# A change to a kernel

A Trainium2 kernel in raw Bass. Each change is traced through the code before it is run; then its result is given, and at the end why.

## The inputs

From the reference program:

~~~python
kernel_name = 'mk_adaln_ffn_d1_seqx_r4_35b4e8'
~~~

The reference program's inputs, by name, type and shape:

~~~text
x: float32 [128, 64, 1024]
cond_128: float32 [128, 128]
L0_cond_W0: float32 [128, 128]
L0_cond_b0: float32 [128]
L0_cond_W1: float32 [128, 128]
L0_cond_b1: float32 [128]
L0_cond_W2: float32 [128, 8]
L0_cond_b2: float32 [8]
L0_cond_weight: float32 [8, 64, 64, 1]
L0_cond_bias_k: float32 [8, 64]
L0_ffn_W_base: float32 [1024, 1024]
L0_ffn_b_base: float32 [1024]
L0_ffn_W_router: float32 [8, 1024]
L0_ffn_A: float32 [8, 16, 1024]
L0_ffn_B: float32 [8, 1024, 16]
~~~

## The kernel

This version passes the check below. Parts that the changes do not touch are left out, as marked.

~~~python
from contextlib import ExitStack
import numpy as np
import concourse.bass as bass
from concourse import mybir
ALU = mybir.AluOpType
ACT = mybir.ActivationFunctionType
F32 = mybir.dt.float32
F32R = mybir.dt.float32r
U32 = mybir.dt.uint32
AX_X = mybir.AxisListType.X
P = 128
BATCH, CH, D = 128, 64, 1024
HID = 128
KERNELS = 8
EXPERTS, RANK = 8, 16
ER = EXPERTS * RANK
PAIR = P // CH
TILES = BATCH // PAIR
UNITS = TILES // 2
BANK = 512
AR = ER + EXPERTS
WIDE = AR + D
HALF = WIDE // 2
PART = HALF // 2
CHUNKS = 4
XBLOCK = CHUNKS * P
WBLOCK = CHUNKS * HALF
CUTS = (0, 384, 772, WIDE)
PIECES = 3
LORA_SCALE = 2.0
ROUTE_STEPS = 9
B11, B21, T1, B22, T2, T4, T3 = range(7)
B12 = T4
PRODUCTS, FIRST_PRODUCTS, FIRST_SPLITS = 7, 8, 4
AT = {"A11": 1, "A12": 2, "S2": 3, "S1": 4, "S3": 5, "S4": 6, "A22": 7}
FIRST_PRODUCT = {("A11", B11): 1, ("A21", B11): 2, ("A12", B21): 3, ("A22", B21): 4, ("A11", B12): 5,
                 ("A21", B12): 6, ("A12", B22): 7, ("A22", B22): 8}
FIRST_SPLIT = {"A11": 1, "A21": 2, "A12": 3, "A22": 4}
FIRST_SLOT = {"A11": 0, "A12": 1, "A21": 2, "A22": 3}
WEIGHT = {"A11": B11, "A12": B21, "S2": T2, "S1": T1, "S3": T3, "S4": B22, "A22": T4}
SLOT = {"A11": 0, "A12": 1, "S2": 2, "S1": 3, "S3": 0, "S4": 1, "A22": 2}
SLOTS = 4
RAW = {"A11": 0, "A12": 1, "A21": 2, "A22": 3, "S2": 0, "S4": 1, "S3": 2}
SUM_AT = {"S1": 1, "S3": 2, "S2": 3, "S4": 4}
SMALL = {}
# ... lines 46 to 50 left out
SMALL_COLS = _at
KEEP_COLS = P + 2 * EXPERTS
GROUPS, GROUP_ROWS = 4, 32
GROUP_COLS = CH * CH // GROUPS
MIX_COLS = GROUP_COLS + P
O_BANK, T_BANK = 4, 7
def accumulators(u):
    return (0, 2) if u % 2 == 0 else (2, 0)
def out_columns(piece):
    first = max(CUTS[piece], AR)
    return slice(first - AR, CUTS[piece + 1] - AR), slice(first - CUTS[piece], CUTS[piece + 1] - CUTS[piece])
def build(nc, x, xT, small, keep, mix_w, wide, b_base, bT, out):
# ... lines 63 to 66 left out
    agg_w_dram = nc.dram_tensor("agg_w_rows", (BATCH * CH, CH), F32, kind="Internal").ap()
    agg_w_pairs = agg_w_dram.rearrange("(t p) o -> t p o", p=P)
    with ExitStack() as ctx:
        def sb(name, shape, dt=F32):
            return ctx.enter_context(nc.sbuf_tensor(name, shape, dt))
        def sem(name):
            return ctx.enter_context(nc.semaphore(name))
# ... lines 74 to 78 left out
        ones_r = sb("ones_r", [P, P], F32R)
# ... lines 80 to 100 left out
        with ExitStack() as start_ctx:
            def start_sb(name, shape, dt=F32):
                return start_ctx.enter_context(nc.sbuf_tensor(name, shape, dt))
# ... lines 104 to 107 left out
            small_sb = start_sb("small_sb", [P, SMALL_COLS])
            ones = start_sb("ones", [P, P])
# ... lines 110 to 121 left out
        b_hi = sb("b_hi", [P, D], F32R)
        b_lo = sb("b_lo", [P, D], F32R)
# ... lines 124 to 130 left out
        ps = ctx.enter_context(nc.psum_tensor("ps", [P, 8, BANK], F32))
        hwT = ps[:, T_BANK, 0:P]
        small_in = sem("small_in")
        keep_in = sem("keep_in")
        mix_w_in = sem("mix_w_in")
        b11_in = [sem("b11_in0"), sem("b11_in1")]
        b12_in = sem("b12_in")
        b21_in = sem("b21_in")
        b22_in = sem("b22_in")
        bT_in = sem("bT_in")
        bias_out_in = sem("bias_out_in")
        zeroed = sem("zeroed")
        ones_done = sem("ones_done")
# ... lines 144 to 155 left out
        w_lo_done = sem("w_lo_done")
        t_made = sem("t_made")
        b_hi_done = sem("b_hi_done")
        b_lo_done = sem("b_lo_done")
# ... lines 160 to 162 left out
        first_xT_in = [sem("first_xT_in0"), sem("first_xT_in1")]
# ... lines 164 to 168 left out
        x_lo_done = sem("x_lo_done")
# ... lines 170 to 172 left out
        product_mm = sem("product_mm")
# ... lines 174 to 176 left out
        z11_summed = sem("z11_summed")
# ... lines 178 to 197 left out
        SPLIT_AT = {"B11": 2, "B21": 3, "B12": 4, "T1": 5, "B22": 6, "T2": 7, "T3": 8, "T4": 9}
        B11_CHUNKS = [slice(0, 2), slice(2, 4)]
        T_AT = {"T1": 1, "T2": 2, "T4": 3, "T3": 4}
        def weight_parts(w):
            return (t3_hi, t3_lo) if w == T3 else (w_hi[:, w, :, :], w_lo[:, w, :, :])
        def chunked(stage):
            return stage.rearrange("p (j n) -> p j n", n=HALF)
        b11_stage = t_stage = chunked(w_stage[:, 0, :])
        b2_stage = t4_stage = chunked(w_stage[:, 1, :])
        b12_stage = chunked(b12_sb[:])
        b22_stage = chunked(b22_sb[:])
        bT_stage = x_sb[:, 1, :]
        def tile_no(u, side):
            return u * 2 + side
        def products(u, name):
            return u * PRODUCTS + (FIRST_PRODUCTS - PRODUCTS + AT[name])
        def splits(u, name):
            return u * PRODUCTS + (FIRST_SPLITS - PRODUCTS + AT[name])
        def sums(u, name):
            return u * 4 + (SUM_AT[name] - 4)
        def raw(name):
            return s1_sb[:] if name == "S1" else xT_sb[:, RAW[name], :]
        def halves(z):
            return z[:, 0:HALF].rearrange("p (k n) -> p k n", k=2), z[:, HALF:WIDE].rearrange("p (k n) -> p k n", k=2)
        z_hi_left, z_hi_right = halves(z_hi)
        z_lo_left, z_lo_right = halves(z_lo)
        def acc(first):
            return ps[:, first:first + 2, 0:PART]
        def columns(k):
            return slice(CUTS[k], CUTS[k + 1])
        def width(k):
            return CUTS[k + 1] - CUTS[k]
        def units(eng, unit):
            for u in (1, 2):
                unit(u, u, False, u == 1)
            with eng.Fori(0, (UNITS - 4) // 2) as turn:
                for i in range(2):
                    unit(turn * 2 + (3 + i), 1 + i, False)
            unit(UNITS - 1, 1, True)
        LAST = UNITS - 1
        block = ctx.enter_context(nc.Block())
        @block.sync
        def _(sp):
            def load_mix(u, side):
                pair = agg_w_pairs[tile_no(u, side)]
                for par in range(PAIR):
                    blk = slice(par * CH, (par + 1) * CH)
                    sp.dma_start(mix[blk, side, blk], pair[blk, :]).then_inc(mix_in[side], 16)
            def load_first_mix(side):
                for par in range(PAIR):
                    b, blk = side * PAIR + par, slice(par * CH, (par + 1) * CH)
                    sp.dma_start(mix[blk, side, blk], agg_w[b:b + 1, :].rearrange("b (i o) -> b i o", i=CH)
                                 ).then_inc(mix_in[side], 16)
            def load_xT(u):
                sp.dma_start(xT_sb[:].rearrange("p b n -> p (b n)"), xT_units[u]).then_inc(xT_in, 16)
            def store(u, side):
                sp.wait_ge(out_done, tile_no(u, side) + 1)
                sp.dma_start(out_tiles[tile_no(u, side)], x_sb[:, side, :]).then_inc(stored[side], 16)
            sp.dma_start(small_sb[:], small).then_inc(small_in, 16)
            sp.dma_start(xT_sb[:, 0, :], xT_units[0][:, 0:XBLOCK]).then_inc(first_xT_in[0], 16)
            for h, js in enumerate(B11_CHUNKS):
                cols = slice(js.start * HALF, js.stop * HALF)
                sp.dma_start(w_stage[:, 0, cols], wide_blocks[0][:, cols]).then_inc(b11_in[h], 16)
            sp.dma_start(keep_sb[:], keep).then_inc(keep_in, 16)
            sp.dma_start(xT_sb[:, 1:4, :].rearrange("p b n -> p (b n)"), xT_units[0][:, XBLOCK:]
                         ).then_inc(first_xT_in[1], 16)
            sp.dma_start(w_stage[:, 1, :], wide_blocks[2]).then_inc(b21_in, 16)
            for r in range(GROUPS):
                rows = slice(r * GROUP_ROWS, r * GROUP_ROWS + KERNELS)
                sp.dma_start(mix_w_sb[rows, :], mix_w[r * KERNELS:(r + 1) * KERNELS, :]).then_inc(mix_w_in, 16)
            sp.dma_start(b12_sb[:], wide_blocks[1]).then_inc(b12_in, 16)
            sp.dma_start(b22_sb[:], wide_blocks[3]).then_inc(b22_in, 16)
            sp.wait_ge(x_lo_done, FIRST_SPLITS)
            load_xT(1)
            sp.wait_ge(zeroed, 2)
            for n in range(2):
                sp.wait_ge(agg_done[n], 4)
            load_first_mix(0)
            load_first_mix(1)
            sp.dma_start(agg_w_dram.rearrange("(b i) o -> b (i o)", b=BATCH), agg_w[:]).then_inc(agg_w_out, 16)
            sp.dma_start(bias_out[:], b_base.partition_broadcast(P)).then_inc(bias_out_in, 16)
            for side in range(2):
                sp.wait_ge(mix_in[side], 16 * PAIR)
            sp.wait_ge(agg_w_out, 16)
            sp.dma_start(bT_stage, bT).then_inc(bT_in, 16)
            sp.wait_ge(mix_lo_done, 2)
            load_mix(1, 0)
            load_mix(1, 1)
            def unit(u, par, last, first=False):
                store(u - 1, 0)
                if not last:
                    sp.wait_ge(mix_lo_done, tile_no(u, 0) + 1)
                    load_mix(u + 1, 0)
                    sp.wait_ge(x_lo_done, splits(u, "A22"))
                    load_xT(u + 1)
                store(u - 1, 1)
                if not last:
                    sp.wait_ge(mix_lo_done, tile_no(u, 1) + 1)
                    load_mix(u + 1, 1)
            units(sp, unit)
            for side in range(2):
                store(LAST, side)
            for side in range(2):
                sp.wait_ge(stored[side], UNITS * 16)
        @block.tensor
        def _(pe):
            def block_part(bank, s, w, part, start, chunks=slice(0, CHUNKS)):
                dst, cols = ps[:, bank + part, 0:PART], slice(part * PART, (part + 1) * PART)
                high, low = weight_parts(w)
                for c in range(chunks.start, chunks.stop):
                    rows, last = slice(c * P, (c + 1) * P), c == CHUNKS - 1
                    first = start and c == 0
                    nc.tensor.matmul(dst, x_hi[:, s, rows], high[:, c, cols], start=first, stop=False,
                                     skip_group_check=True)
                    nc.tensor.matmul(dst, x_hi[:, s, rows], low[:, c, cols], start=False, stop=False,
                                     skip_group_check=True)
                    mm = nc.tensor.matmul(dst, x_lo[:, s, rows], high[:, c, cols], start=False, stop=last,
                                          skip_group_check=True)
                return mm
            def first_product(bank, name, w, start):
                for part in range(2):
                    mm = block_part(bank, FIRST_SLOT[name], w, part, start)
                mm.then_inc(product_mm, 1)
            def product_part(bank, name, part, start):
                return block_part(bank, SLOT[name], WEIGHT[name], part, start)
            def product(bank, name, start):
                for part in range(2):
                    mm = product_part(bank, name, part, start)
                mm.then_inc(product_mm, 1)
            def column_sums(bank, w, start=False, stop=False):
                high, low = weight_parts(w)
                for part in range(2):
                    dst, cols = ps[:, bank + part, 0:PART], slice(part * PART, (part + 1) * PART)
                    for c in range(CHUNKS):
                        nc.tensor.matmul(dst, ones_r[:], high[:, c, cols], start=start and c == 0, stop=False)
                        mm = nc.tensor.matmul(dst, ones_r[:], low[:, c, cols], start=False,
                                              stop=stop and c == CHUNKS - 1)
                if stop:
                    mm.then_inc(col_mm, 1)
            def mixed(side, k):
                dst = ps[:, O_BANK + k, 0:width(k)]
                nc.tensor.matmul(dst, mix_hi[:, side, :], z_hi[:, columns(k)], start=True, stop=False)
                nc.tensor.matmul(dst, mix_lo[:, side, :], z_hi[:, columns(k)], start=False, stop=False)
                return nc.tensor.matmul(dst, mix_hi[:, side, :], z_lo[:, columns(k)], start=False, stop=True)
            def mix_upper(u):
                pe.wait_ge(mix_lo_done, tile_no(u, 0) + 1)
                pe.wait_ge(z11_lo_done, u + 1)
                mixed(0, 0).then_inc(ar_mm, 1)
                pe.wait_ge(z12_lo_done, u + 1)
                mixed(0, 1)
                mixed(0, 2).then_inc(mixed_mm, 1)
            def mix_lower(u):
                pe.wait_ge(mix_lo_done, tile_no(u, 1) + 1)
                pe.wait_ge(z22_lo_done, u + 1)
                pe.wait_ge(out_done, tile_no(u, 0) + 1)
                mixed(1, 0).then_inc(ar_mm, 1)
                mixed(1, 1)
                mixed(1, 2).then_inc(mixed_mm, 1)
            def expert_part(stat, mov):
                for k in range(PIECES):
                    res, at = out_columns(k)
                    mm = nc.tensor.matmul(ps[:, O_BANK + k, at], stat[:], mov[:, res], start=False, stop=True,
                                          skip_group_check=True)
                return mm
            def experts(u, side):
                pe.wait_ge(hwT_hi_done, tile_no(u, side) + 1)
                expert_part(hwT_hi, b_hi)
                expert_part(hwT_hi, b_lo)
                pe.wait_ge(hwT_lo_done, tile_no(u, side) + 1)
                expert_part(hwT_lo, b_hi).then_inc(out_mm, 1)
            def transpose_hw(u, side):
                pe.wait_ge(hw_done, tile_no(u, side) + 1)
                nc.tensor.transpose(hwT, hw[:], ident).then_inc(hwT_mm, 1)
            def chain(dst, stat, mov, done):
                nc.tensor.matmul(dst, stat, mov, start=True, stop=True).then_inc(done, 1)
            def aggregate(half):
                for r in range(GROUPS):
                    rows = slice(r * GROUP_ROWS, r * GROUP_ROWS + KERNELS)
                    chain(ps[:, O_BANK + r, :], attT[rows, :], mix_w_sb[rows, half * BANK:(half + 1) * BANK], agg_mm)
            pe.wait_ge(small_in, 16)
            chain(ps[:, 4, 0:BATCH], small_sb[:, SMALL["w0"]], small_sb[:, SMALL["condT"]], cond_mm)
            pe.wait_ge(gelu_done, 1)
            chain(ps[:, 5, 0:BATCH], small_sb[:, SMALL["w1"]], h1T[:], cond_mm)
            pe.wait_ge(gelu_done, 2)
            chain(ps[:, 4, 0:KERNELS], h2T[:], small_sb[:, SMALL["w2"]], cond_mm)
            a, b = accumulators(0)
            pe.wait_ge(x_lo_done, FIRST_SPLIT["A11"])
            for h, js in enumerate(B11_CHUNKS):
                pe.wait_ge(w_lo_done, h + 1)
                for part in range(2):
                    mm = block_part(b, FIRST_SLOT["A11"], B11, part, True, js)
            mm.then_inc(product_mm, 1)
            pe.wait_ge(keep_in, 16)
            pe.wait_ge(att_step, 4)
            nc.tensor.transpose(ps[:, 5, 0:BATCH], att[:], ident).then_inc(cond_mm, 1)
            pe.wait_ge(x_lo_done, FIRST_SPLIT["A21"])
            first_product(a, "A21", B11, True)
            pe.wait_ge(mix_w_in, 16 * GROUPS)
            pe.wait_ge(attT_done, 1)
            aggregate(0)
            pe.wait_ge(x_lo_done, FIRST_SPLIT["A12"])
            pe.wait_ge(w_lo_done, SPLIT_AT["B21"])
            first_product(b, "A12", B21, False)
            for n in range(2):
                pe.wait_ge(agg_done[n], 2)
            aggregate(1)
            pe.wait_ge(x_lo_done, FIRST_SPLIT["A22"])
            first_product(a, "A22", B21, False)
            pe.wait_ge(ones_done, 1)
            for n in range(2):
                pe.wait_ge(agg_done[n], 4)
            chain(ps[:, O_BANK, 0:BATCH], mix_w_sb[0:KERNELS, GROUP_COLS:MIX_COLS], attT[0:KERNELS, :], agg_b_mm)
            column_sums(O_BANK + 2, B11, start=True)
            column_sums(O_BANK + 2, B21, stop=True)
            pe.wait_ge(w_lo_done, SPLIT_AT["B12"])
            pe.wait_ge(z11_summed, 1)
            first_product(b, "A11", B12, True)
            pe.wait_ge(agg_b_done, 2)
            first_product(O_BANK, "A21", B12, True)
            pe.wait_ge(col_sum_done, 1)
            column_sums(O_BANK + 2, B12, start=True)
            pe.wait_ge(w_lo_done, SPLIT_AT["B22"])
            first_product(b, "A12", B22, False)
            first_product(O_BANK, "A22", B22, False)
            column_sums(O_BANK + 2, B22, stop=True)
            pe.wait_ge(z22_summed, 1)
            pe.wait_ge(col_sum_done, 2)
            mix_upper(0)
            def unit(u, par, last, first=False):
                a, b = accumulators(par)
                pe.wait_ge(z12_summed, u)
                pe.wait_ge(x_lo_done, splits(u, "A11"))
                product(a, "A11", True)
                pe.wait_ge(z21_lo_done, u)
                pe.wait_ge(x_lo_done, splits(u, "A12"))
                product_part(b, "A12", 0, True)
                transpose_hw(u - 1, 0)
                product_part(b, "A12", 1, True).then_inc(product_mm, 1)
                if first:
                    pe.wait_ge(b_lo_done, 1)
                experts(u - 1, 0)
                pe.wait_ge(p1_saved, u)
                if first:
                    pe.wait_ge(w_lo_done, SPLIT_AT["T2"])
                pe.wait_ge(x_lo_done, splits(u, "S2"))
                product(a, "S2", False)
                mix_lower(u - 1)
                pe.wait_ge(z11_summed, u + 1)
                pe.wait_ge(x_lo_done, splits(u, "S1"))
                product(b, "S1", True)
                pe.wait_ge(u2_saved, u)
                if first:
                    pe.wait_ge(w_lo_done, SPLIT_AT["T3"])
                pe.wait_ge(x_lo_done, splits(u, "S3"))
                product_part(a, "S3", 0, False)
                transpose_hw(u - 1, 1)
                product_part(a, "S3", 1, False).then_inc(product_mm, 1)
                experts(u - 1, 1)
                pe.wait_ge(p5_saved, u)
                pe.wait_ge(x_lo_done, splits(u, "S4"))
                product(b, "S4", False)
                pe.wait_ge(z22_summed, u + 1)
                if first:
                    pe.wait_ge(w_lo_done, SPLIT_AT["T4"])
                pe.wait_ge(x_lo_done, splits(u, "A22"))
                product(a, "A22", False)
                pe.wait_ge(out_done, tile_no(u - 1, 1) + 1)
                mix_upper(u)
# ... lines 466 to 473 left out
        def _(act):
            def x_high(name):
                nc.scalar.copy(x_hi[:, SLOT[name], :], raw(name)).then_inc(x_hi_done, 1)
            def mix_high(u, side):
                act.wait_ge(mix_in[side], u * (16 * PAIR) + 16 * PAIR)
                nc.scalar.copy(mix_hi[:, side, :], mix[:, side, :]).then_inc(mix_hi_done, 1)
            def gate(u, side):
                act.wait_ge(routed, tile_no(u, side) * ROUTE_STEPS + 4)
                nc.scalar.activation(ratio[:], top_gap[:], ACT.Exp).then_inc(ratio_done, 1)
            def hwT_high(u, side):
                act.wait_ge(hwT_mm, tile_no(u, side) + 1)
                nc.scalar.copy(hwT_hi[:], hwT).then_inc(hwT_hi_done, 1)
            def save(dst, first, done):
                nc.scalar.copy(dst[:], acc(first)).then_inc(done, 1)
            def z11_high(u):
                act.wait_ge(z11_summed, u + 1)
                nc.scalar.copy(z_hi_left, sum1[:]).then_inc(z11_hi_done, 1)
            def z12_high(u):
                act.wait_ge(z12_summed, u + 1)
                nc.scalar.copy(z_hi_right, sum2[:]).then_inc(z12_hi_done, 1)
            def z21_high(u, a):
                act.wait_ge(mixed_mm, tile_no(u, 0) + 1)
                act.wait_ge(product_mm, u * PRODUCTS + FIRST_PRODUCTS)
                nc.scalar.copy(z_hi_left, acc(a)).then_inc(z21_hi_done, 1)
            def z22_high(u):
                act.wait_ge(z22_summed, u + 1)
                nc.scalar.copy(z_hi_right, sum3[:]).then_inc(z22_hi_done, 1)
            def first_x_high(name):
                nc.scalar.copy(x_hi[:, FIRST_SLOT[name], :], xT_sb[:, RAW[name], :]).then_inc(x_hi_done, 1)
            def split_weight(n, stage, js=slice(0, CHUNKS)):
                nc.scalar.copy(weight_parts(n)[0][:, js, :], stage[:, js, :]).then_inc(w_hi_done, 1)
            def aggregated(half):
                for r in range(2, GROUPS):
                    act.wait_ge(agg_mm, half * GROUPS + r + 1)
                    at = r * GROUP_COLS + half * BANK
                    nc.scalar.copy(agg_w[:, at:at + BANK], ps[:, O_BANK + r, :]).then_inc(agg_done[1], 1)
            def column_sum(half):
                act.wait_ge(col_mm, half + 1)
                cols = col_sum[:, half * HALF:(half + 1) * HALF].rearrange("p (k n) -> p k n", k=2)
                nc.scalar.copy(cols, acc(O_BANK + 2)).then_inc(col_sum_done, 1)
            act.wait_ge(small_in, 16)
            act.wait_ge(cond_mm, 1)
            nc.scalar.activation(h1T[:], ps[:, 4, 0:BATCH], ACT.Gelu,
                                 bias=small_sb[:, SMALL["b0"]]).then_inc(gelu_done, 1)
            act.wait_ge(cond_mm, 2)
            nc.scalar.activation(h2T[:], ps[:, 5, 0:BATCH], ACT.Gelu,
                                 bias=small_sb[:, SMALL["b1"]]).then_inc(gelu_done, 1)
            act.wait_ge(first_xT_in[0], 16)
            first_x_high("A11")
            act.wait_ge(b11_in[0], 16)
            split_weight(B11, b11_stage, B11_CHUNKS[0])
            act.wait_ge(att_step, 2)
            nc.scalar.activation(score_exp[:], score[:], ACT.Exp, bias=neg_max[:, 0:1],
                                 accum_out=exp_sum[:, 0:1]).then_inc(score_exped, 1)
            act.wait_ge(b11_in[1], 16)
            split_weight(B11, b11_stage, B11_CHUNKS[1])
            act.wait_ge(first_xT_in[1], 16)
            first_x_high("A21")
            act.wait_ge(cond_mm, 4)
            nc.scalar.copy(attT[:], ps[:, 5, 0:BATCH]).then_inc(attT_done, 1)
            act.wait_ge(b21_in, 16)
            split_weight(B21, b2_stage)
            first_x_high("A12")
            first_x_high("A22")
            aggregated(0)
            act.wait_ge(zeroed, 2)
            nc.scalar.copy(ones_r[:], ones[:]).then_inc(ones_done, 1)
            act.wait_ge(b12_in, 16)
            split_weight(B12, b12_stage)
            aggregated(1)
            a, b = accumulators(0)
            act.wait_ge(product_mm, FIRST_PRODUCT["A12", B21])
            save(sum1, b, z11_summed)
            act.wait_ge(t_made, T_AT["T1"])
            split_weight(T1, t_stage)
            act.wait_ge(b22_in, 16)
            split_weight(B22, b22_stage)
            z11_high(0)
            column_sum(0)
            for side in range(2):
                mix_high(0, side)
            act.wait_ge(t_made, T_AT["T2"])
            split_weight(T2, t_stage)
            act.wait_ge(xT_in, 16)
            act.wait_ge(product_mm, FIRST_PRODUCT["A11", B12])
            x_high("A11")
            act.wait_ge(product_mm, FIRST_PRODUCT["A12", B22])
            save(sum2, b, z12_summed)
            z12_high(0)
            x_high("A12")
            act.wait_ge(product_mm, FIRST_PRODUCT["A22", B22])
            save(sum3, O_BANK, z22_summed)
            column_sum(1)
            act.wait_ge(t_made, T_AT["T3"])
            split_weight(T3, t_stage)
            act.wait_ge(bT_in, 16)
            nc.scalar.copy(b_hi[:], bT_stage).then_inc(b_hi_done, 1)
            split_weight(T4, t4_stage)
            def unit(u, par, last, first=False):
                a, b = accumulators(par)
                z21_high(u - 1, b)
                act.wait_ge(s_made, sums(u, "S2"))
                x_high("S2")
                x_high("S1")
                z22_high(u - 1)
                gate(u - 1, 0)
                mix_high(u, 0)
                act.wait_ge(product_mm, products(u, "A11"))
                save(sum1, a, p1_saved)
                x_high("S3")
                hwT_high(u - 1, 0)
                act.wait_ge(s_made, sums(u, "S4"))
                act.wait_ge(product_mm, products(u, "A12"))
                x_high("S4")
                act.wait_ge(product_mm, products(u, "S2"))
                save(sum2, a, u2_saved)
                x_high("A22")
                act.wait_ge(mixed_mm, tile_no(u - 1, 1) + 1)
                mix_high(u, 1)
                gate(u - 1, 1)
                act.wait_ge(product_mm, products(u, "S1"))
                save(sum3, b, p5_saved)
                hwT_high(u - 1, 1)
                z11_high(u)
                if not last:
                    act.wait_ge(xT_in, u * 16 + 16)
                    act.wait_ge(product_mm, products(u, "S3"))
                    x_high("A11")
                z12_high(u)
                if not last:
                    act.wait_ge(product_mm, products(u, "S4"))
                    x_high("A12")
            units(act, unit)
            z21_high(LAST, accumulators(LAST)[0])
            z22_high(LAST)
            gate(LAST, 0)
# ... lines 610 to 613 left out
        def _(pool):
            nc.gpsimd.memset(ones[:], 1.0).then_inc(zeroed, 1)
            nc.gpsimd.memset(mix[:], 0.0).then_inc(zeroed, 1)
            def mix_low(u, side):
                pool.wait_ge(mix_hi_done, tile_no(u, side) + 1)
                nc.gpsimd.tensor_tensor(mix_lo[:, side, :], mix[:, side, :], mix_hi[:, side, :].bitcast(F32),
                                        ALU.subtract).then_inc(mix_lo_done, 1)
            def add_x(u, side):
                t = tile_no(u, side)
                pool.wait_ge(biased, t + 1)
                pool.dma_start(x_sb[:, side, :], x_tiles[t], accum_op=ALU.add).then_inc(x_in[side], 16)
# ... lines 625 to 627 left out
            add_x(0, 1)
            def unit(u, par, last, first=False):
                mix_low(u, 0)
                mix_low(u, 1)
                add_x(u, 0)
                add_x(u, 1)
            units(pool, unit)
        @block.vector
        def _(dve):
            def x_low(u, name):
                dve.wait_ge(x_hi_done, splits(u, name))
                nc.vector.tensor_tensor(x_lo[:, SLOT[name], :], raw(name), x_hi[:, SLOT[name], :].bitcast(F32),
                                        ALU.subtract).then_inc(x_lo_done, 1)
            def make_s1(u):
                nc.vector.tensor_tensor(raw("S1"), raw("A21"), raw("A22"), ALU.add).then_inc(s_made, 1)
            def make_s3(u):
                dve.wait_ge(s_made, sums(u, "S1"))
                nc.vector.tensor_tensor(raw("S3"), raw("A11"), raw("A21"), ALU.subtract).then_inc(s_made, 1)
            def make_s2(u):
                dve.wait_ge(s_made, sums(u, "S3"))
                nc.vector.tensor_tensor(raw("S2"), raw("S1"), raw("A11"), ALU.subtract).then_inc(s_made, 1)
            def make_s4(u):
                dve.wait_ge(s_made, sums(u, "S2"))
                nc.vector.tensor_tensor(raw("S4"), raw("A12"), raw("S2"), ALU.subtract).then_inc(s_made, 1)
            def add_acc(dst, first, done):
                nc.vector.tensor_tensor(dst[:], acc(first), dst[:], ALU.add).then_inc(done, 1)
            def z11_low(u):
                dve.wait_ge(z11_hi_done, u + 1)
                nc.vector.tensor_tensor(z_lo_left, sum1[:], z_hi_left.bitcast(F32), ALU.subtract
                                        ).then_inc(z11_lo_done, 1)
            def z12_low(u):
                dve.wait_ge(z12_hi_done, u + 1)
                nc.vector.tensor_tensor(z_lo_right, sum2[:], z_hi_right.bitcast(F32), ALU.subtract
                                        ).then_inc(z12_lo_done, 1)
            def z21_low(u, a):
                dve.wait_ge(z21_hi_done, u + 1)
                nc.vector.tensor_tensor(z_lo_left, acc(a), z_hi_left.bitcast(F32), ALU.subtract
                                        ).then_inc(z21_lo_done, 1)
            def z22_low(u):
                dve.wait_ge(z22_hi_done, u + 1)
                nc.vector.tensor_tensor(z_lo_right, sum3[:], z_hi_right.bitcast(F32), ALU.subtract
                                        ).then_inc(z22_lo_done, 1)
            def route(u, side):
                t = tile_no(u, side)
                step = t * ROUTE_STEPS
                dve.wait_ge(ar_mm, t + 1)
                logits, lora = slice(ER, AR), slice(0, ER)
                nc.vector.scalar_tensor_tensor(ar[:, logits], col_sum[:, logits], agg_b[:, bass.ds(t, 1)],
                                               ps[:, O_BANK, logits], ALU.mult, ALU.add).then_inc(routed, 1)
                dve.wait_ge(routed, step + 1)
                nc.vector.scalar_tensor_tensor(ar[:, lora], col_sum[:, lora], agg_b[:, bass.ds(t, 1)],
                                               ps[:, O_BANK, lora], ALU.mult, ALU.add).then_inc(routed, 1)
                nc.vector.max(top_val[:], ar[:, logits]).then_inc(routed, 1)
                dve.wait_ge(routed, step + 3)
                nc.vector.tensor_tensor(top_gap[:], top_val[:, 1:2], top_val[:, 0:1],
                                        ALU.subtract).then_inc(routed, 1)
                nc.vector.max_index(top_idx[:], top_val[:], ar[:, logits]).then_inc(routed, 1)
                dve.wait_ge(routed, step + 5)
                nc.vector.tensor_tensor(picked[:], expert_no,
                                        top_idx[:, 0:2].unsqueeze(2).to_broadcast([P, 2, EXPERTS]),
                                        ALU.is_equal).then_inc(routed, 1)
                dve.wait_ge(ratio_done, t + 1)
                nc.vector.tensor_scalar(scaled_sum[:], ratio[:], 1.0 / LORA_SCALE, 1.0 / LORA_SCALE,
                                        ALU.mult, ALU.add).then_inc(routed, 1)
                dve.wait_ge(routed, step + 6)
                nc.vector.scalar_tensor_tensor(expert_w[:], picked[:, 1, :], ratio[:, 0:1], picked[:, 0, :],
                                               ALU.mult, ALU.add).then_inc(routed, 1)
                dve.wait_ge(routed, step + 7)
                nc.vector.reciprocal(first_w[:], scaled_sum[:]).then_inc(routed, 1)
                dve.wait_ge(routed, step + 9)
                nc.vector.scalar_tensor_tensor(
                    hw[:].rearrange("p (e r) -> p e r", e=EXPERTS),
                    ar[:, lora].rearrange("p (e r) -> p e r", e=EXPERTS), first_w[:, 0:1],
                    expert_w[:].unsqueeze(2).to_broadcast([P, EXPERTS, RANK]), ALU.mult, ALU.mult).then_inc(hw_done, 1)
            def hwT_low(u, side):
                dve.wait_ge(hwT_hi_done, tile_no(u, side) + 1)
                nc.vector.tensor_tensor(hwT_lo[:], hwT, hwT_hi[:].bitcast(F32), ALU.subtract).then_inc(hwT_lo_done, 1)
            def result(u, side):
                t = tile_no(u, side)
                dve.wait_ge(x_in[side], u * 16 + 16)
                dve.wait_ge(out_mm, t + 1)
                res, at = out_columns(0)
                nc.vector.tensor_tensor(x_sb[:, side, res], ps[:, O_BANK, at], x_sb[:, side, res], ALU.add)
                rest = x_sb[:, side, res.stop:D].rearrange("p (k n) -> p k n", k=2)
                nc.vector.tensor_tensor(rest, ps[:, O_BANK + 1:O_BANK + 3, out_columns(1)[1]], rest,
                                        ALU.add).then_inc(out_done, 1)
            def put_biases(u, side):
                nc.vector.scalar_tensor_tensor(x_sb[:, side, :], col_sum[:, AR:WIDE],
                                               agg_b[:, bass.ds(tile_no(u, side), 1)], bias_out[:], ALU.mult, ALU.add
                                               ).then_inc(biased, 1)
            def split_weight(n, at, stage, js=slice(0, CHUNKS)):
                dve.wait_ge(w_hi_done, at)
                high, low = weight_parts(n)
                nc.vector.tensor_tensor(low[:, js, :], stage[:, js, :], high[:, js, :].bitcast(F32),
                                        ALU.subtract).then_inc(w_lo_done, 1)
            def first_x_low(name):
                dve.wait_ge(x_hi_done, FIRST_SPLIT[name])
                nc.vector.tensor_tensor(x_lo[:, FIRST_SLOT[name], :], xT_sb[:, RAW[name], :],
                                        x_hi[:, FIRST_SLOT[name], :].bitcast(F32), ALU.subtract).then_inc(x_lo_done, 1)
            def make_t(dst, left, right):
                nc.vector.tensor_tensor(dst, left, right, ALU.subtract).then_inc(t_made, 1)
            def aggregated(half):
                for r in range(2):
                    dve.wait_ge(agg_mm, half * GROUPS + r + 1)
                    at = r * GROUP_COLS + half * BANK
                    nc.vector.tensor_copy(agg_w[:, at:at + BANK], ps[:, O_BANK + r, :]).then_inc(agg_done[0], 1)
            nc.vector.memset(att[:], 0.0).then_inc(att_step, 1)
            first_x_low("A11")
            split_weight(B11, 1, b11_stage, B11_CHUNKS[0])
            dve.wait_ge(small_in, 16)
            dve.wait_ge(cond_mm, 3)
            nc.vector.tensor_tensor(score[:], ps[:, 4, 0:KERNELS], small_sb[:, SMALL["b2"]],
                                    ALU.add).then_inc(att_scored, 1)
            dve.wait_ge(att_scored, 1)
            nc.vector.tensor_reduce(neg_max[:], score[:], AX_X, ALU.max, negate=True).then_inc(att_step, 1)
            dve.wait_ge(score_exped, 1)
            nc.vector.reciprocal(exp_inv[:], exp_sum[:]).then_inc(att_step, 1)
            dve.wait_ge(att_step, 3)
            nc.vector.tensor_scalar(att[:].rearrange("p (r k) -> p r k", r=GROUPS)[:, :, 0:KERNELS],
                                    score_exp[:].unsqueeze(1).to_broadcast([P, GROUPS, KERNELS]),
                                    exp_inv[:, 0:1], None, ALU.mult).then_inc(att_step, 1)
            split_weight(B11, 2, b11_stage, B11_CHUNKS[1])
            first_x_low("A21")
            split_weight(B21, SPLIT_AT["B21"], b2_stage)
            first_x_low("A12")
            first_x_low("A22")
            aggregated(0)
            dve.wait_ge(b12_in, 16)
            dve.wait_ge(w_lo_done, SPLIT_AT["B11"])
            make_t(t_stage, b12_stage, b11_stage)
            split_weight(B12, SPLIT_AT["B12"], b12_stage)
            aggregated(1)
            dve.wait_ge(agg_b_mm, 1)
            for par in range(PAIR):
                rows = slice(par * CH, (par + 1) * CH)
                of_tiles = ps[rows, O_BANK, 0:BATCH].rearrange("p (t par) -> p t par", par=PAIR)[:, :, par]
                nc.vector.tensor_copy(agg_b[rows, :], of_tiles).then_inc(agg_b_done, 1)
            split_weight(T1, SPLIT_AT["T1"], t_stage)
            split_weight(B22, SPLIT_AT["B22"], b22_stage)
            dve.wait_ge(w_lo_done, SPLIT_AT["T1"])
            dve.wait_ge(t_made, T_AT["T1"])
            make_t(t_stage, b22_stage, t_stage)
            z11_low(0)
            dve.wait_ge(xT_in, 16)
            make_s1(1)
            make_s3(1)
            split_weight(T2, SPLIT_AT["T2"], t_stage)
            make_t(t4_stage, b2_stage, t_stage)
            x_low(1, "A11")
            z12_low(0)
            dve.wait_ge(w_lo_done, SPLIT_AT["T2"])
            dve.wait_ge(t_made, T_AT["T4"])
            make_t(t_stage, b22_stage, b12_stage)
            x_low(1, "A12")
            dve.wait_ge(x_lo_done, splits(1, "A11"))
            make_s2(1)
            dve.wait_ge(bias_out_in, 16)
            dve.wait_ge(agg_w_out, 16)
            dve.wait_ge(col_sum_done, 2)
            put_biases(0, 0)
            def unit(u, par, last, first=False):
                a, b = accumulators(par)
                z21_low(u - 1, b)
                route(u - 1, 0)
                x_low(u, "S2")
                z22_low(u - 1)
                if first:
                    dve.wait_ge(b_hi_done, 1)
                    nc.vector.tensor_tensor(b_lo[:], bT_stage, b_hi[:].bitcast(F32), ALU.subtract
                                            ).then_inc(b_lo_done, 1)
                hwT_low(u - 1, 0)
                x_low(u, "S1")
                dve.wait_ge(p1_saved, u)
                dve.wait_ge(product_mm, products(u, "A12"))
                add_acc(sum1, b, z11_summed)
                result(u - 1, 0)
                if first:
                    split_weight(T3, SPLIT_AT["T3"], t_stage)
                    dve.wait_ge(b_lo_done, 1)
                    put_biases(0, 1)
                x_low(u, "S3")
                dve.wait_ge(x_lo_done, splits(u, "A12"))
                make_s4(u)
                x_low(u, "S4")
                x_low(u, "A22")
                if first:
                    split_weight(T4, SPLIT_AT["T4"], t4_stage)
                route(u - 1, 1)
                hwT_low(u - 1, 1)
                dve.wait_ge(stored[0], u * 16)
                z11_low(u)
                put_biases(u, 0)
                dve.wait_ge(p5_saved, u)
                dve.wait_ge(product_mm, products(u, "S3"))
                add_acc(sum3, a, z22_summed)
                result(u - 1, 1)
                if not last:
                    dve.wait_ge(xT_in, u * 16 + 16)
                    make_s1(u + 1)
                    make_s3(u + 1)
                    x_low(u + 1, "A11")
                dve.wait_ge(u2_saved, u)
                dve.wait_ge(product_mm, products(u, "S4"))
                add_acc(sum2, b, z12_summed)
                z12_low(u)
                if not last:
                    x_low(u + 1, "A12")
                    dve.wait_ge(x_lo_done, splits(u + 1, "A11"))
                    dve.wait_ge(stored[1], u * 16)
                    make_s2(u + 1)
                else:
                    dve.wait_ge(stored[1], u * 16)
                put_biases(u, 1)
# ... lines 841 to 849 left out
def kernel(x, cond_128, L0_cond_W0, L0_cond_b0, L0_cond_W1, L0_cond_b1, L0_cond_W2, L0_cond_b2,
# ... lines 851 to 853 left out
    def lay(a):
        return np.ascontiguousarray(a)
    x = np.asarray(x)
    small = np.zeros((P, SMALL_COLS), x.dtype)
# ... lines 858 to 866 left out
    keep[:, P:] = np.tile(np.arange(EXPERTS), 2)
# ... lines 868 to 872 left out
    mix_w[:, :, GROUP_COLS:] = np.tile(np.asarray(L0_cond_bias_k), (1, PAIR))
# ... lines 874 to 884 left out
    ins = [nc.dram_tensor("in_" + name, a.shape, mybir.dt.from_np(a.dtype), kind="ExternalInput").ap()
           for name, a in arrays.items()]
    out = nc.dram_tensor("result", (BATCH * CH, D), F32, kind="ExternalOutput").ap()
# ... lines 888 to 891 left out
~~~

## The check

Each version is built for the chip and then run in the instruction-level simulator with its race detector on. The run must end, and the outputs must be finite and agree with the reference within bounds. A version can fail by a data race, a semaphore race, a deadlock, NaN or inf, wrong values, a read of memory that it has not written, or a refusal by the build. The simulator fills memory that was never written with NaN and refuses most reads of bytes that still belong to an earlier tile.

## Change 1, to the kernel above

~~~diff
--- before.py
+++ after.py
@@ -253,11 +253,12 @@
             def store(u, side):
                 sp.wait_ge(out_done, tile_no(u, side) + 1)
                 sp.dma_start(out_tiles[tile_no(u, side)], x_sb[:, side, :]).then_inc(stored[side], 16)
-            sp.dma_start(small_sb[:], small).then_inc(small_in, 16)
             sp.dma_start(xT_sb[:, 0, :], xT_units[0][:, 0:XBLOCK]).then_inc(first_xT_in[0], 16)
             for h, js in enumerate(B11_CHUNKS):
                 cols = slice(js.start * HALF, js.stop * HALF)
                 sp.dma_start(w_stage[:, 0, cols], wide_blocks[0][:, cols]).then_inc(b11_in[h], 16)
+                if h == 0:
+                    sp.dma_start(small_sb[:], small).then_inc(small_in, 16)
             sp.dma_start(keep_sb[:], keep).then_inc(keep_in, 16)
             sp.dma_start(xT_sb[:, 1:4, :].rearrange("p b n -> p (b n)"), xT_units[0][:, XBLOCK:]
                          ).then_inc(first_xT_in[1], 16)
@@ -374,44 +375,48 @@
                 for r in range(GROUPS):
                     rows = slice(r * GROUP_ROWS, r * GROUP_ROWS + KERNELS)
                     chain(ps[:, O_BANK + r, :], attT[rows, :], mix_w_sb[rows, half * BANK:(half + 1) * BANK], agg_mm)
+            a, b = accumulators(0)
+            pe.wait_ge(x_lo_done, FIRST_SPLIT["A11"])
+            pe.wait_ge(w_lo_done, 1)
+            for part in range(2):
+                block_part(b, FIRST_SLOT["A11"], B11, part, True, B11_CHUNKS[0])
             pe.wait_ge(small_in, 16)
             chain(ps[:, 4, 0:BATCH], small_sb[:, SMALL["w0"]], small_sb[:, SMALL["condT"]], cond_mm)
+            pe.wait_ge(w_lo_done, 2)
+            for part in range(2):
+                mm = block_part(b, FIRST_SLOT["A11"], B11, part, True, B11_CHUNKS[1])
+            mm.then_inc(product_mm, 1)
             pe.wait_ge(gelu_done, 1)
             chain(ps[:, 5, 0:BATCH], small_sb[:, SMALL["w1"]], h1T[:], cond_mm)
+            pe.wait_ge(x_lo_done, FIRST_SPLIT["A21"])
+            block_part(a, FIRST_SLOT["A21"], B11, 0, True)
             pe.wait_ge(gelu_done, 2)
             chain(ps[:, 4, 0:KERNELS], h2T[:], small_sb[:, SMALL["w2"]], cond_mm)
-            a, b = accumulators(0)
-            pe.wait_ge(x_lo_done, FIRST_SPLIT["A11"])
-            for h, js in enumerate(B11_CHUNKS):
-                pe.wait_ge(w_lo_done, h + 1)
-                for part in range(2):
-                    mm = block_part(b, FIRST_SLOT["A11"], B11, part, True, js)
-            mm.then_inc(product_mm, 1)
+            block_part(a, FIRST_SLOT["A21"], B11, 1, True).then_inc(product_mm, 1)
+            pe.wait_ge(x_lo_done, FIRST_SPLIT["A12"])
+            pe.wait_ge(w_lo_done, SPLIT_AT["B21"])
+            block_part(b, FIRST_SLOT["A12"], B21, 0, False)
             pe.wait_ge(keep_in, 16)
             pe.wait_ge(att_step, 4)
             nc.tensor.transpose(ps[:, 5, 0:BATCH], att[:], ident).then_inc(cond_mm, 1)
-            pe.wait_ge(x_lo_done, FIRST_SPLIT["A21"])
-            first_product(a, "A21", B11, True)
+            block_part(b, FIRST_SLOT["A12"], B21, 1, False).then_inc(product_mm, 1)
             pe.wait_ge(mix_w_in, 16 * GROUPS)
             pe.wait_ge(attT_done, 1)
             aggregate(0)
-            pe.wait_ge(x_lo_done, FIRST_SPLIT["A12"])
-            pe.wait_ge(w_lo_done, SPLIT_AT["B21"])
-            first_product(b, "A12", B21, False)
+            pe.wait_ge(x_lo_done, FIRST_SPLIT["A22"])
+            first_product(a, "A22", B21, False)
             for n in range(2):
                 pe.wait_ge(agg_done[n], 2)
             aggregate(1)
-            pe.wait_ge(x_lo_done, FIRST_SPLIT["A22"])
-            first_product(a, "A22", B21, False)
+            pe.wait_ge(w_lo_done, SPLIT_AT["B12"])
+            pe.wait_ge(z11_summed, 1)
+            first_product(b, "A11", B12, True)
             pe.wait_ge(ones_done, 1)
             for n in range(2):
                 pe.wait_ge(agg_done[n], 4)
             chain(ps[:, O_BANK, 0:BATCH], mix_w_sb[0:KERNELS, GROUP_COLS:MIX_COLS], attT[0:KERNELS, :], agg_b_mm)
             column_sums(O_BANK + 2, B11, start=True)
             column_sums(O_BANK + 2, B21, stop=True)
-            pe.wait_ge(w_lo_done, SPLIT_AT["B12"])
-            pe.wait_ge(z11_summed, 1)
-            first_product(b, "A11", B12, True)
             pe.wait_ge(agg_b_done, 2)
             first_product(O_BANK, "A21", B12, True)
             pe.wait_ge(col_sum_done, 1)
@@ -511,41 +516,40 @@
                 act.wait_ge(col_mm, half + 1)
                 cols = col_sum[:, half * HALF:(half + 1) * HALF].rearrange("p (k n) -> p k n", k=2)
                 nc.scalar.copy(cols, acc(O_BANK + 2)).then_inc(col_sum_done, 1)
+            act.wait_ge(first_xT_in[0], 16)
+            first_x_high("A11")
+            for h, js in enumerate(B11_CHUNKS):
+                act.wait_ge(b11_in[h], 16)
+                split_weight(B11, b11_stage, js)
+            act.wait_ge(first_xT_in[1], 16)
+            first_x_high("A21")
             act.wait_ge(small_in, 16)
             act.wait_ge(cond_mm, 1)
             nc.scalar.activation(h1T[:], ps[:, 4, 0:BATCH], ACT.Gelu,
                                  bias=small_sb[:, SMALL["b0"]]).then_inc(gelu_done, 1)
+            act.wait_ge(b21_in, 16)
+            split_weight(B21, b2_stage)
             act.wait_ge(cond_mm, 2)
             nc.scalar.activation(h2T[:], ps[:, 5, 0:BATCH], ACT.Gelu,
                                  bias=small_sb[:, SMALL["b1"]]).then_inc(gelu_done, 1)
-            act.wait_ge(first_xT_in[0], 16)
-            first_x_high("A11")
-            act.wait_ge(b11_in[0], 16)
-            split_weight(B11, b11_stage, B11_CHUNKS[0])
+            first_x_high("A12")
+            first_x_high("A22")
             act.wait_ge(att_step, 2)
             nc.scalar.activation(score_exp[:], score[:], ACT.Exp, bias=neg_max[:, 0:1],
                                  accum_out=exp_sum[:, 0:1]).then_inc(score_exped, 1)
-            act.wait_ge(b11_in[1], 16)
-            split_weight(B11, b11_stage, B11_CHUNKS[1])
-            act.wait_ge(first_xT_in[1], 16)
-            first_x_high("A21")
+            act.wait_ge(zeroed, 2)
+            nc.scalar.copy(ones_r[:], ones[:]).then_inc(ones_done, 1)
             act.wait_ge(cond_mm, 4)
             nc.scalar.copy(attT[:], ps[:, 5, 0:BATCH]).then_inc(attT_done, 1)
-            act.wait_ge(b21_in, 16)
-            split_weight(B21, b2_stage)
-            first_x_high("A12")
-            first_x_high("A22")
-            aggregated(0)
-            act.wait_ge(zeroed, 2)
-            nc.scalar.copy(ones_r[:], ones[:]).then_inc(ones_done, 1)
             act.wait_ge(b12_in, 16)
             split_weight(B12, b12_stage)
-            aggregated(1)
+            aggregated(0)
             a, b = accumulators(0)
             act.wait_ge(product_mm, FIRST_PRODUCT["A12", B21])
             save(sum1, b, z11_summed)
             act.wait_ge(t_made, T_AT["T1"])
             split_weight(T1, t_stage)
+            aggregated(1)
             act.wait_ge(b22_in, 16)
             split_weight(B22, b22_stage)
             z11_high(0)
@@ -557,6 +561,8 @@
             act.wait_ge(xT_in, 16)
             act.wait_ge(product_mm, FIRST_PRODUCT["A11", B12])
             x_high("A11")
+            act.wait_ge(bT_in, 16)
+            nc.scalar.copy(b_hi[:], bT_stage).then_inc(b_hi_done, 1)
             act.wait_ge(product_mm, FIRST_PRODUCT["A12", B22])
             save(sum2, b, z12_summed)
             z12_high(0)
@@ -564,11 +570,6 @@
             act.wait_ge(product_mm, FIRST_PRODUCT["A22", B22])
             save(sum3, O_BANK, z22_summed)
             column_sum(1)
-            act.wait_ge(t_made, T_AT["T3"])
-            split_weight(T3, t_stage)
-            act.wait_ge(bT_in, 16)
-            nc.scalar.copy(b_hi[:], bT_stage).then_inc(b_hi_done, 1)
-            split_weight(T4, t4_stage)
             def unit(u, par, last, first=False):
                 a, b = accumulators(par)
                 z21_high(u - 1, b)
@@ -585,12 +586,17 @@
                 act.wait_ge(s_made, sums(u, "S4"))
                 act.wait_ge(product_mm, products(u, "A12"))
                 x_high("S4")
+                if first:
+                    act.wait_ge(t_made, T_AT["T3"])
+                    split_weight(T3, t_stage)
                 act.wait_ge(product_mm, products(u, "S2"))
                 save(sum2, a, u2_saved)
                 x_high("A22")
                 act.wait_ge(mixed_mm, tile_no(u - 1, 1) + 1)
                 mix_high(u, 1)
                 gate(u - 1, 1)
+                if first:
+                    split_weight(T4, t4_stage)
                 act.wait_ge(product_mm, products(u, "S1"))
                 save(sum3, b, p5_saved)
                 hwT_high(u - 1, 1)
@@ -733,36 +739,36 @@
                     nc.vector.tensor_copy(agg_w[:, at:at + BANK], ps[:, O_BANK + r, :]).then_inc(agg_done[0], 1)
             nc.vector.memset(att[:], 0.0).then_inc(att_step, 1)
             first_x_low("A11")
-            split_weight(B11, 1, b11_stage, B11_CHUNKS[0])
+            for h, js in enumerate(B11_CHUNKS):
+                split_weight(B11, h + 1, b11_stage, js)
+            first_x_low("A21")
+            split_weight(B21, SPLIT_AT["B21"], b2_stage)
             dve.wait_ge(small_in, 16)
             dve.wait_ge(cond_mm, 3)
             nc.vector.tensor_tensor(score[:], ps[:, 4, 0:KERNELS], small_sb[:, SMALL["b2"]],
                                     ALU.add).then_inc(att_scored, 1)
             dve.wait_ge(att_scored, 1)
             nc.vector.tensor_reduce(neg_max[:], score[:], AX_X, ALU.max, negate=True).then_inc(att_step, 1)
+            first_x_low("A12")
             dve.wait_ge(score_exped, 1)
             nc.vector.reciprocal(exp_inv[:], exp_sum[:]).then_inc(att_step, 1)
             dve.wait_ge(att_step, 3)
             nc.vector.tensor_scalar(att[:].rearrange("p (r k) -> p r k", r=GROUPS)[:, :, 0:KERNELS],
                                     score_exp[:].unsqueeze(1).to_broadcast([P, GROUPS, KERNELS]),
                                     exp_inv[:, 0:1], None, ALU.mult).then_inc(att_step, 1)
-            split_weight(B11, 2, b11_stage, B11_CHUNKS[1])
-            first_x_low("A21")
-            split_weight(B21, SPLIT_AT["B21"], b2_stage)
-            first_x_low("A12")
             first_x_low("A22")
-            aggregated(0)
             dve.wait_ge(b12_in, 16)
             dve.wait_ge(w_lo_done, SPLIT_AT["B11"])
             make_t(t_stage, b12_stage, b11_stage)
+            aggregated(0)
             split_weight(B12, SPLIT_AT["B12"], b12_stage)
             aggregated(1)
+            split_weight(T1, SPLIT_AT["T1"], t_stage)
             dve.wait_ge(agg_b_mm, 1)
             for par in range(PAIR):
                 rows = slice(par * CH, (par + 1) * CH)
                 of_tiles = ps[rows, O_BANK, 0:BATCH].rearrange("p (t par) -> p t par", par=PAIR)[:, :, par]
                 nc.vector.tensor_copy(agg_b[rows, :], of_tiles).then_inc(agg_b_done, 1)
-            split_weight(T1, SPLIT_AT["T1"], t_stage)
             split_weight(B22, SPLIT_AT["B22"], b22_stage)
             dve.wait_ge(w_lo_done, SPLIT_AT["T1"])
             dve.wait_ge(t_made, T_AT["T1"])
@@ -774,6 +780,8 @@
             split_weight(T2, SPLIT_AT["T2"], t_stage)
             make_t(t4_stage, b2_stage, t_stage)
             x_low(1, "A11")
+            dve.wait_ge(b_hi_done, 1)
+            nc.vector.tensor_tensor(b_lo[:], bT_stage, b_hi[:].bitcast(F32), ALU.subtract).then_inc(b_lo_done, 1)
             z12_low(0)
             dve.wait_ge(w_lo_done, SPLIT_AT["T2"])
             dve.wait_ge(t_made, T_AT["T4"])
@@ -791,10 +799,6 @@
                 route(u - 1, 0)
                 x_low(u, "S2")
                 z22_low(u - 1)
-                if first:
-                    dve.wait_ge(b_hi_done, 1)
-                    nc.vector.tensor_tensor(b_lo[:], bT_stage, b_hi[:].bitcast(F32), ALU.subtract
-                                            ).then_inc(b_lo_done, 1)
                 hwT_low(u - 1, 0)
                 x_low(u, "S1")
                 dve.wait_ge(p1_saved, u)
~~~

### Trace

1. Hunks in order.
- SP: the `small_sb` load moves behind `xT_sb[:, 0, :]` and the first half of `w_stage[:, 0, :]`. It touches `small_in`.
- PE preamble: the conditioning chains (banks 4 and 5, `cond_mm`) are interleaved with the first products (banks 0-3, `product_mm`). `first_product(b, "A11", B12, True)` moves above the column sums.
- ACT preamble: x and weight splits go before the Gelus; `ones_r`, `aggregated(0)` and `aggregated(1)` move later.
- ACT: `b_hi` moves to just after `x_high("A11")`. The splits of T3 and T4 leave the preamble and enter `unit` under `if first`.
- DVE preamble: reordered splits, `aggregated(0)` after `make_t`, T1's split before the `agg_b` copies.
- DVE: the `b_lo` subtraction moves from `unit` to the preamble (`b_lo_done`).

2. SP. `small_in` has one increment of 16 and its waits are all `>= 16`. No SP wait stands before that DMA, so it always issues.

3. PE counters. `product_mm` is raised by A11·B11 (1), A21·B11 (2), A12·B21 (3), A22·B21 (4) and A11·B12 (5), which matches `FIRST_PRODUCT`. `cond_mm` goes w0, w1, w2, transpose: 1 to 4. Both keep their meaning.

4. PE accumulation. `accumulators(0)` is `(0, 2)`, so b is banks 2-3 and a is banks 0-1. With `B11_CHUNKS[0]`, c = 0 starts the group. With `B11_CHUNKS[1]`, c = 2, 3 and `first = start and c == 0` is false, so it adds. The chains in between target banks 4 and 5, and the Trainium skill states that a first matmul clears bits only in its own bank. A21 part 0 opens bank 0 and part 1 opens bank 1. Each group stays intact.

5. Does A11·B12 overwrite b too early? It still follows `pe.wait_ge(z11_summed, 1)`, raised by `save(sum1, b, z11_summed)` after `product_mm` reaches 3. That line orders the overwrite.

6. Banks 4 and 5. The w2 chain into bank 4 follows `gelu_done` 2, past the Gelu that read bank 4. The transpose into bank 5 also follows `gelu_done` 2. `aggregate(0)` follows `attT_done`, whose chain back through `att_step` 4 includes the score read of bank 4. Ordered.

7. Preamble progress. PE needs `x_lo_done` 1 and `w_lo_done` 1; ACT makes x_hi A11 and B11's halves from DMAs, and DVE answers with both lows. `cond_mm` 1 lets ACT pass the first Gelu and split B21 (`w_hi_done` 3). DVE takes `first_x_low("A21")` (x_hi 2 already made) and B21, then waits `cond_mm` 3. PE reaches that through `w_lo_done` 2, `gelu_done` 1, `x_lo_done` 2 and `gelu_done` 2. ACT then makes x_hi A12 and A22 before `att_step` 2, so DVE's `first_x_low("A12")` does not block. After `score_exped`, DVE brings `att_step` to 4, PE transposes, and ACT copies `attT`. No cycle there.

8. Aggregation. DVE `aggregated(0)` follows `make_t` T1, and B12's high part on ACT precedes ACT's `aggregated(0)`. PE's `aggregate(1)` waits `agg_done[n]` 2 from both. ACT's `aggregated(1)` follows `save(sum1...)` and `t_made` 1, both already reachable (product 3, `make_t` before `aggregated(0)`). PE's A11·B12 needs `w_lo_done` 4, which DVE's B12 split gives before its `aggregated(1)`. It advances.

9. Split order. ACT gives `w_hi_done`: B11 1 and 2, B21 3, B12 4, T1 5, B22 6, T2 7, then T3 8, T4 9. DVE follows the same order. `SPLIT_AT` is met in number; the new positions of 8 and 9 need tracing inside `unit`.

10. `b_hi` earlier. It follows `bT_in`, so its source has landed; `bT` itself follows `agg_w_out` and `mix_in`. The old place also stood behind `act.wait_ge(t_made, T_AT["T3"])`, after the last reads of `b12_stage` and `b22_stage`. `b_hi` is allocated after `start_ctx` closes, so it may reuse start buffers. The declarations of those buffers are left out (partly left out: kernel), so whether `b_hi` or `b_lo` overlaps one still read by `make_t` T3 cannot be settled. DVE's new `b_lo` waits `b_hi_done` 1, which ACT reaches, and `put_biases(0, 1)` still waits `b_lo_done`, so `bT_stage` is read before it is overwritten.

11. Unit u = 1, `first` true. Can ACT reach T3's split when DVE needs it? ACT's order is now:
`act.wait_ge(s_made, sums(u, "S4"))`, `act.wait_ge(product_mm, products(u, "A12"))`, `x_high("S4")`, then `split_weight(T3, t_stage)`.
`sums(1, "S4")` = 1·4 + (4 − 4) = 4, so ACT must see `s_made` at 4 before it raises `w_hi_done` to 8.

12. Who raises `s_made` to 4? The DVE preamble runs `make_s1(1)`, `make_s3(1)` and `make_s2(1)`: 3. The fourth is `make_s4(u)` inside `unit`. The DVE order there, unaltered by the last hunk, is:
`result(u - 1, 0)`, then `if first: split_weight(T3, SPLIT_AT["T3"], t_stage)`, `b_lo_done`, `put_biases(0, 1)`, `x_low(u, "S3")`, the `x_lo_done` wait, `make_s4(u)`.
The split begins with `dve.wait_ge(w_hi_done, at)` where at = 8.

13. Can another increment satisfy either wait? `w_hi_done` stands at 7 after T2. T4, its only further increment, is later in ACT's same unit, behind `gate(u - 1, 1)`. `s_made` stands at 3; the next unit's `make_s1` comes after `make_s4` on DVE. So DVE waits for ACT's T3 split, and ACT waits for DVE's `make_s4`, which stands behind DVE's wait. The two queues are in order, so neither can step past. Before the change T3 was split in ACT's preamble, ahead of the S4 wait.

14. Do both engines arrive there? DVE passes `result(0, 0)` after `x_in[0]` and `out_mm` 1. PE's `experts(0, 0)` needs `hwT_low(0, 0)`, given earlier on DVE from ACT's `hwT_high(0, 0)`, which precedes the S4 wait. PE's own T3 wait is later, at S3. Any earlier stop would also be a hang; otherwise the cycle closes here.

15. T4 is behind the same block: ACT's split sits after T3's, and DVE's after `x_low(u, "A22")`. It adds no earlier fault.

16. Weighing. The ACT-DVE cycle in the first unit (`s_made` 4 against `w_hi_done` 8) is certain on every schedule. The possible overlap behind the earlier `b_hi` and `b_lo` writes is earlier in time but rests on unseen allocations. The forecast is a deadlock.

Verdict before the run: it deadlocks (chance of passing: 2 in 100).

### Result

The version deadlocked.

~~~text
DeadlockException: Deadlock detected!
simulate(): machine quiescent with 8 timeline(s) still parked — deadlock:
  Core 0: DVE waits for ACT, ACT waits for DVE.
  The program has branches, so an instruction said to be still to come may never run.
  Core 0: DVE is stuck at I-2413 (TensorTensor, kernel.py:727): w_hi_done (Sem124) is 7 and must be >= 8. ACT I-1910 (TensorCopy, kernel.py:509) would add 1, but comes 2 instructions after I-1907, where ACT is stuck; 1 more instruction would add to it.
  Core 0: ACT is stuck at I-1907 (EventSemaphore, just before kernel.py:481): s_made (Sem140) is 3 and must be >= 4. DVE I-2420 (TensorTensor, kernel.py:657) would add 1, but comes 4 instructions after I-2413, where DVE is stuck; 16 more instructions would add to it.
  Core 0: SP is stuck at I-88 (DMACopy, kernel.py:245): mix_lo_done (Sem145) is 2 and must be >= 3. PL I-2221 (TensorTensor, kernel.py:625) would add 1, but comes 1 instruction after I-2219, where PL is stuck; 9 more instructions would add to it.
  Core 0: PE is stuck at I-688 (EventSemaphore, just before kernel.py:311): u2_saved (Sem148) is 0 and must be >= 1. ACT I-1912 (TensorCopy, kernel.py:492) would add 1, but comes 3 instructions after I-1907, where ACT is stuck; 4 more instructions would add to it.
  Core 0: PL is stuck at I-2219 (DMACopy, kernel.py:630): biased (Sem143) is 1 and must be >= 2. DVE I-2415 (TensorScalarPtr, kernel.py:721) would add 1, but comes 1 instruction after I-2413, where DVE is stuck; 10 more instructions would add to it.
~~~

## Trying a fix

Steps 11 to 13 found this: ACT I-1907 wants `s_made` 4 (has 3), DVE I-2413 wants `w_hi_done` 8 (has 7). T3's copy must precede ACT's S4 wait. Step 15 misses a twin: T4's copy follows `gate(u - 1, 1)`, whose `routed` count DVE gives only after splitting T4; it must precede that gate.

~~~diff
--- before.py
+++ after.py
@@ -584,10 +584,10 @@
                 x_high("S3")
                 hwT_high(u - 1, 0)
+                if first:
+                    act.wait_ge(t_made, T_AT["T3"])
+                    split_weight(T3, t_stage)
                 act.wait_ge(s_made, sums(u, "S4"))
                 act.wait_ge(product_mm, products(u, "A12"))
                 x_high("S4")
-                if first:
-                    act.wait_ge(t_made, T_AT["T3"])
-                    split_weight(T3, t_stage)
                 act.wait_ge(product_mm, products(u, "S2"))
                 save(sum2, a, u2_saved)
@@ -595,7 +595,7 @@
                 act.wait_ge(mixed_mm, tile_no(u - 1, 1) + 1)
                 mix_high(u, 1)
-                gate(u - 1, 1)
                 if first:
                     split_weight(T4, t4_stage)
+                gate(u - 1, 1)
                 act.wait_ge(product_mm, products(u, "S1"))
                 save(sum3, b, p5_saved)
~~~

T3's copy now needs only `t_made` 4, which DVE's preamble gives. T4's copy follows `mixed_mm` 2 and `mix_in[1]`, neither of which needs DVE's T4 split, so `route(0, 1)` can run and release the gate. The order 8, then 9 on `w_hi_done` stays, and the last reads of B12 remain earlier. The remaining risk is an overlap of `b_hi` or `b_lo` with a start buffer in left-out lines. A pass is likelier. Chance of passing: 83 in 100.

The patched version passed the check.

The run confirms that both moves together clear the deadlock, and no data race appeared; neither move was run alone, and nothing was run on a chip. The patch cures the fault and keeps both splits in `unit`; it gives up T3's place behind `x_high("S4")` and T4's behind `gate(u - 1, 1)`. "T3's copy now needs only `t_made` 4" is too narrow: it also queues behind ACT's earlier waits, such as `hwT_mm` 1 in `hwT_high(0, 0)`.

## Why change 1 failed

Each engine takes its stream in order, so two waits on different engines deadlock when each one's missing increment stands behind the other. The rule comes from the code and the message. Before the change ACT split T3 and T4 in its preamble, ahead of every wait in `unit`. The Trainium skill's page on debugging hangs lists unsatisfiable semaphore waits as a cause, so a chip would hang too (not run).

The trace in hindsight. The forecast was right, and steps 11 to 13 decided it; their counts recount correctly. Step 1 is false on one point: on ACT the `ones_r` copy moves earlier, ahead of the `attT` copy and `aggregated(0)`, not later. It is also loose on the splits: only those of A11, B11 and A21 go before both Gelus. The verdict does not rest on either. Step 15 is incomplete: "T4 is behind the same block" passes over the cycle of T4's own, although step 13 had already placed that split behind `gate(u - 1, 1)`. Step 10 rested on left-out allocations; the patched version keeps the early `b_hi` and `b_lo` writes, and the simulator met no fault from them; the allocations themselves are not printed.

To carry over. When one engine's half of a producer-consumer pair is moved, into a loop body or elsewhere in its queue, compare its new place with the partner's place against every wait in between on both queues. After closing one cycle, test the next moved pair for a cycle of its own.
